# A change to a kernel

A Trainium2 kernel in Tile for eight cores. Each change is traced through the code before it is run; then its result is given, and at the end why.

## The inputs

From the reference program:

~~~python
kernel_name = 'mk_decoder_preln_d1_seqx_r8_6a9439'
~~~

The reference program's inputs, by name, type and shape, before any split over the cores:

~~~text
x: bfloat16 [4, 256, 128]
ctx_1024: bfloat16 [4, 64, 128]
L0_attn_w_qkv: bfloat16 [128, 384]
L0_attn_ln_w: bfloat16 [128]
L0_attn_w_proj: bfloat16 [128, 128]
L0_xattn_ln_gamma: bfloat16 [128]
L0_xattn_ln_beta: bfloat16 [128]
L0_xattn_w_q: bfloat16 [128, 1024]
L0_xattn_w_kv: bfloat16 [128, 2048]
L0_xattn_w_out: bfloat16 [1024, 128]
L0_xattn_b_out: bfloat16 [128]
L0_xattn_gate: bfloat16 [1]
L0_ffn_router_w: bfloat16 [16, 128]
L0_ffn_bias: bfloat16 [16]
L0_ffn_gate_w: bfloat16 [16, 128, 128]
L0_ffn_up_w: bfloat16 [16, 128, 128]
L0_ffn_down_w: bfloat16 [16, 128, 128]
L0_ffn_sh_gate_w: bfloat16 [128, 256]
L0_ffn_sh_up_w: bfloat16 [128, 256]
L0_ffn_sh_down_w: bfloat16 [256, 128]
~~~

## The kernel

This version passes the check below.

~~~python
import ml_dtypes
import numpy as np
import concourse.bass as bass
import concourse.tile as tile
from concourse import mybir
from concourse.libnrt import PhysicalAddress, logical_to_physical_core_id
from concourse.replica_groups import get_dma_mask_from_physical
DP = ("core_a", "core_b", "hbm")
F32 = mybir.dt.float32
F32R = mybir.dt.float32r
F16 = mybir.dt.float16
BF = mybir.dt.bfloat16
I32 = mybir.dt.int32
ALU = mybir.AluOpType
ACT = mybir.ActivationFunctionType
AX = mybir.AxisListType
def input_shard_spec():
    return {
        "x": (("core_a", "core_b"), "hbm", None),
        "ctx_1024": (("core_a", "core_b"), None, None),
    }
def _consts():
    p = np.arange(128)
    pos = p % 16 * 2 + p % 32 // 16
    mask_t = np.where(pos[:, None] > pos[None, :32], -1e30, 0.0)
    mask_s = np.where(pos[None, :32] > pos[:, None], -1e30, 0.0)
    ones_bd = (p[:, None] // 32 == (np.arange(128)[None, :] // 8) % 4).astype(np.float64)
    blk2 = (p[:, None] // 64 == np.arange(2)[None, :]).astype(np.float64)
    c = np.concatenate([mask_t, mask_s, ones_bd, blk2], axis=1)
    return np.ascontiguousarray(c.astype(ml_dtypes.bfloat16))
def kernel(tc: tile.TileContext, ins: dict, outs: list) -> None:
    nc = tc.nc
    sp = nc.sync
    P = 128
    cst = nc.inline_tensor(_consts(), name="kconsts")
    low = nc.inline_tensor(
        np.ascontiguousarray(np.broadcast_to(np.r_[-2.0 - np.arange(16) * 2.0**-19, 3e38], (128, 17)).astype(np.float32)), name="klow"
    )
    with tc.sbuf_pool(name="sb", bufs=1) as sb, tc.psum_pool(name="ps", bufs=1) as ps:
        def st(shape, dt, name):
            return sb.tile(list(shape), dt, name=name)
        def bank(i, shape, dt, name):
            return ps.tile(list(shape), dt, name=name, tag="b%d" % i)
        mine = st([P, 128], BF, "mine")
        near = st([P, 2, 2, 128], BF, "near")
        far = st([P, 2, 2, 128], BF, "far")
        ET = mybir.EngineType
        with tc.manual_schedule(engines={ET.PE, ET.DVE, ET.Activation, ET.Pool, ET.SP}):
            _body(tc, nc, ins, st, bank, cst, low, mine, (near, far))
        with tc.collective(replica_groups=[list(range(8))], shared_outs=[near[:], far[:]], sems=2) as cc:
            for arm in tc.SwitchCoreId([ET.Pool], n=128):
                r = arm.logical % 8
                phys = [logical_to_physical_core_id(arm.logical - r + k, arm.node_id_4) for k in range(8)]
                masks = [get_dma_mask_from_physical(k, phys[0]) for k in phys]
                to = PhysicalAddress.from_phys(phys[0], node_id=arm.node_id_4)
                land, sem = (near, cc.sems[0]) if r < 4 else (far, cc.sems[1])
                pieces = []
                for g in range(4):
                    for i in range(2):
                        o = 32 * g + 16 * i
                        d = 64 * (r % 2) + 16 * g
                        dst = bass.Dst(land[d:d + 16, r // 2 % 2, i, :], rid=to.rid, pnc=to.pnc, write_sem=sem.sem)
                        pieces.append(([bass.Src(mine[o:o + 16, :])], [dst]))
                cc.remote_dma_fused([bass.RemoteDMATransfer(dma_engine_mask=masks[r], pieces=pieces)])
                if r == 0:
                    for h, t in ((0, near), (1, far)):
                        cc.wait_inc(cc.sems[h], sum(bin(m).count("1") for m in masks[4 * h:4 * h + 4]), acquire=[t[:]])
        rows = outs[0][:, :, :].flatten_outer_dims().rearrange("(h s p i) f -> h p s (i f)", h=2, s=2, i=2)
        sp.dma_start(out=rows[0], in_=near[:].rearrange("p s i f -> p s (i f)"))
        sp.dma_start(out=rows[1], in_=far[:].rearrange("p s i f -> p s (i f)"))
def _body(tc, nc, ins, st, bank, cst, low, mine, landing):
    P = 128
    pe, act, dve, pool, sp = nc.tensor, nc.scalar, nc.vector, nc.gpsimd, nc.sync
    x_sb = st([P, 128], BF, "x_sb")
    wqkv = st([P, 384], BF, "wqkv")
    ctx = st([64, 128], BF, "ctx")
    cs_t = st([P, 194], BF, "cs_t")
    lnw = st([P, 128], BF, "lnw")
    wkv = st([P, 2048], BF, "wkv")
    wq2 = st([P, 1024], BF, "wq2")
    wp = st([P, 128], BF, "wp")
    wo2 = st([P, 8, 128], BF, "wo2")
    gb = st([P, 2], BF, "gb")
    gate = st([P, 1], BF, "gate")
    bo = st([P, 1], BF, "bo")
    rw = st([16, 128], BF, "rw")
    rbias = st([P, 16], BF, "rbias")
    masked = st([P, 17], F32, "masked")
    gw = st([P, 18, 128], BF, "gw")
    uw = st([P, 18, 128], BF, "uw")
    dw = st([P, 18, 128], BF, "dw")
    sp.dma_start(out=x_sb[:], in_=ins["x"][:, :, :].flatten_outer_dims())
    act.dma_start(out=wqkv[:], in_=ins["L0_attn_w_qkv"][:, :])
    sp.dma_start(out=ctx[:], in_=ins["ctx_1024"][:, :, :].flatten_outer_dims())
    act.dma_start(out=lnw[:], in_=ins["L0_attn_ln_w"][:].unsqueeze(0).broadcast_to([P, 128]))
    sp.dma_start(out=cs_t[:], in_=cst[:, :])
    sp.dma_start(out=wkv[:], in_=ins["L0_xattn_w_kv"][:, :])
    sp.dma_start(out=wq2[:], in_=ins["L0_xattn_w_q"][:, :])
    sp.dma_start(out=wp[:], in_=ins["L0_attn_w_proj"][:, :])
    sp.dma_start(out=wo2[:], in_=ins["L0_xattn_w_out"][:, :].rearrange("(j p) n -> p j n", p=128))
    sp.dma_start(out=bo[:], in_=ins["L0_xattn_b_out"][:].unsqueeze(1))
    sp.dma_start(out=gw[:, 16:18, :], in_=ins["L0_ffn_sh_gate_w"][:, :].rearrange("d (s f) -> d s f", s=2))
    sp.dma_start(out=uw[:, 16:18, :], in_=ins["L0_ffn_sh_up_w"][:, :].rearrange("d (s f) -> d s f", s=2))
    sp.dma_start(out=gw[:, 0:16, :], in_=ins["L0_ffn_gate_w"][:, :, :].rearrange("e d f -> d e f"))
    sp.dma_start(out=uw[:, 0:16, :], in_=ins["L0_ffn_up_w"][:, :, :].rearrange("e d f -> d e f"))
    sp.dma_start(out=dw[:, 16:18, :], in_=ins["L0_ffn_sh_down_w"][:, :].rearrange("(s f) d -> f s d", s=2))
    sp.dma_start(out=dw[:, 0:16, :], in_=ins["L0_ffn_down_w"][:, :, :].rearrange("e f d -> f e d"))
    ident_t = st([P, 128], BF, "ident")
    id16_t = st([P, 128], F16, "id16")
    onesf = st([P, 128], BF, "onesf")
    kh = st([P, 4, 136], F16, "kh")
    kl = st([P, 4, 136], F16, "kl")
    vh = st([P, 128], F16, "vh")
    sel = st([P, 4, 4, 32], F16, "sel")
    qh = st([P, 4, 160], F16, "qh")
    ql = st([P, 4, 160], F16, "ql")
    dve.memset(onesf[:], 1.0)
    pool.affine_select(
        out=ident_t[:], in_=onesf[:], pattern=[[-1, 128]], compare_op=ALU.is_equal, fill=0.0, base=0, channel_multiplier=1
    )
    pool.tensor_copy(id16_t[:], ident_t[:])
    ident, id16, ones = ident_t[:], id16_t[:], onesf[:]
    c5 = st([P, 4], F32, "c5")
    dve.memset(c5[:, 1:2], 1e-10)
    dve.memset(c5[:, 2:3], -0.5)
    perm = st([P, 128], BF, "perm")
    dve.tensor_copy(
        perm[:].rearrange("p (g i q) -> p g i q", g=4, i=2), ident.rearrange("p (g q i) -> p g i q", g=4, i=2)
    )
    for t in (kh, qh, kl, ql):
        dve.memset(t[:].rearrange("p a x -> p (a x)").bitcast(F32), 0.0)
    dve.tensor_copy(sel[:], id16_t[:].rearrange("p (g k) -> p g k", k=32).unsqueeze(2).broadcast_to([P, 4, 4, 32]))
    pool.dma_start(out=rw[:], in_=ins["L0_ffn_router_w"][:, :])
    pool.dma_start(out=gate[:], in_=ins["L0_xattn_gate"][:].unsqueeze(0).broadcast_to([P, 1]))
    pool.dma_start(out=gb[:, 0:1], in_=ins["L0_xattn_ln_gamma"][:].unsqueeze(1))
    pool.dma_start(out=gb[:, 1:2], in_=ins["L0_xattn_ln_beta"][:].unsqueeze(1))
    w2 = st([P, 128], F32, "w2")
    pool.tensor_tensor(out=w2[:], in0=lnw[:], in1=lnw[:], op=ALU.mult)
    pool.dma_start(out=rbias[:], in_=ins["L0_ffn_bias"][:].unsqueeze(0).broadcast_to([P, 16]))
    mask_t = cs_t[:, 0:32]
    mask_s = cs_t[:, 32:64]
    ones_bd = cs_t[:, 64:192]
    blk2 = cs_t[:, 192:194]
    act.preload_act_table_set("natural_log_exp_and_others")
    def kview(t):
        return t[:, :, 0:128].rearrange("p a (r e) -> p a r e", e=32)[:, :, :, 0:8]
    def qview(t):
        return t[:, :, 0:32]
    def kflat(t, a):
        return t[:].rearrange("p a x -> p (a x)")[:, a * 128:(a + 1) * 128]
    fill_rhs = ones.unsqueeze(1).broadcast_to([P, 2, 128])
    wcount = [0]
    def warm(n, b, m=128):
        t = bank(b, [P, 256], F32, "warm%d" % wcount[0])
        wcount[0] += 1
        for k in range(n):
            pe.matmul(t[0:m, :], ones[:, 0:m], fill_rhs, start=True, stop=True)
    warm(8, 7)
    xT_ps = bank(0, [P, 128], BF, "xT_ps")
    pe.transpose(xT_ps[:], x_sb[:], perm[:])
    xp = bank(3, [P, 128], F32, "xp")
    pe.matmul(xp[:], perm[:], x_sb[:], start=True, stop=True)
    warm(1, 7)
    xT = st([P, 128], BF, "xT")
    dve.tensor_copy(xT[:], xT_ps[:])
    cs_ps, csb, qkv = {}, {}, {}
    for c, o, cb, qb in (("k", 128, 2, 1), ("q", 0, 4, 5), ("v", 256, 6, 0)):
        cs_t2 = bank(cb, [P, 128], F32, "cs_" + c)
        qkv_t = bank(qb, [P, 128], F32, "qkv_" + c)
        cs_ps[c], qkv[c] = cs_t2, qkv_t
        pe.matmul(cs_t2[:], ones, wqkv[:, o:o + 128], start=True, stop=True)
        pe.matmul(qkv_t[:], xT[:], wqkv[:, o:o + 128], start=True, stop=True)
        csb[c] = st([P, 128], F32, "csb_" + c)
        act.copy(csb[c][:], cs_t2[:])
    cT_ps = bank(2, [P, 64], BF, "cT_ps")
    pe.transpose(cT_ps[:], ctx[:], ident[0:64, 0:64])
    cT = st([P, 64], BF, "cT")
    ST = [bank(3, [P, 256], F32, "STa"), bank(7, [P, 256], F32, "STb")]
    for t in ST:
        pe.matmul(t[:], ident, mask_t.unsqueeze(1).broadcast_to([P, 8, 32]), start=True, stop=False)
    warm(4, 4)
    stt = st([P, 6], F32, "stt")
    mv = st([P, 2], F32, "mv")
    nmu = st([P, 1], F32, "nmu")
    epsp = st([P, 1], F32, "epsp")
    kc = st([P, 128], F32, "kc")
    qc = st([P, 128], F32, "qc")
    vc = st([P, 128], F32, "vc")
    ss = st([P, 2], F32, "ss")
    ssq = st([P, 1], F32, "ssq")
    junk = st([P, 2, 128], F32, "junk")
    dve.bn_stats(stt[:], xp[:])
    dve.bn_aggr(mv[:], stt[:])
    dve.tensor_scalar(out=nmu[:], in0=mv[:, 0:1], scalar1=-1.0, scalar2=None, op0=ALU.mult)
    dve.tensor_scalar(out=epsp[:], in0=mv[:, 1:2], scalar1=1e-5, scalar2=1e-6, op0=ALU.add, op1=ALU.mult)
    dve.tensor_scalar(out=ss[:, 1:2], in0=mv[:, 1:2], scalar1=1e-5, scalar2=128.0 * (1.0 - 1e-6), op0=ALU.add, op1=ALU.mult)
    def center(dst, c):
        if c == "v":
            dve.scalar_tensor_tensor(out=dst[:], in0=csb[c][:], scalar=nmu[:], in1=qkv[c][:], op0=ALU.mult, op1=ALU.add)
        else:
            dve.scalar_tensor_tensor(
                out=dst[:], in0=csb[c][:], scalar=mv[:, 0:1], in1=qkv[c][:], op0=ALU.mult, op1=ALU.subtract
            )
    lnk = st([P, 2], F32, "lnk")
    lnq = st([P, 1], F32, "lnq")
    rk = st([P, 2], F32, "rk")
    rq = st([P, 1], F32, "rq")
    center(kc, "k")
    act.activation(out=junk[:, 1, :], in_=kc[:], func=ACT.Square, accum_out=ss[:, 0:1])
    center(qc, "q")
    dve.scalar_tensor_tensor(out=junk[:, 0, :], in0=qc[:], scalar=1.0, in1=qc[:], op0=ALU.mult, op1=ALU.mult, accum_out=ssq[:])
    act.activation(out=lnk[:], in_=ss[:], func=ACT.Ln, bias=epsp[:], scale=1.0 / 128)
    act.activation(out=lnq[:], in_=ssq[:], func=ACT.Ln, bias=epsp[:], scale=1.0 / 128)
    act.activation(out=rk[:], in_=lnk[:], func=ACT.Exp, scale=-0.5)
    act.activation(out=rq[:], in_=lnq[:], func=ACT.Exp, scale=-0.5)
    kw = st([P, 128], F32, "kw")
    center(vc, "v")
    dve.scalar_tensor_tensor(out=kw[:], in0=kc[:], scalar=float(8.0**-0.5), in1=w2[:], op0=ALU.mult, op1=ALU.mult)
    kr = "p (r a d) -> p a r d"
    qr = "p (r e) -> p r e"
    kw_v = kw[:].rearrange(kr, r=4, a=4)
    dve.tensor_scalar(out=kview(kh), in0=kw_v, scalar1=rk[:, 0:1], scalar2=None, op0=ALU.mult)
    act.activation(out=qview(qh), in_=qc[:].rearrange(qr, r=4), func=ACT.Copy, scale=rq[:])
    act.activation(out=vh[:], in_=vc[:], func=ACT.Copy, scale=rk[:, 1:2])
    kn = st([P, 128], F32, "kn")
    qn = st([P, 128], F32, "qn")
    dve.tensor_scalar(out=kn[:], in0=kw[:], scalar1=rk[:, 0:1], scalar2=None, op0=ALU.mult)
    dve.tensor_copy(cT[:], cT_ps[:])
    dve.tensor_tensor(out=kview(kl), in0=kn[:].rearrange(kr, r=4, a=4), in1=kview(kh), op=ALU.subtract)
    pool.tensor_tensor(out=qn[:], in0=qc[:], in1=rq[:].broadcast_to([P, 128]), op=ALU.mult)
    pool.tensor_tensor(out=qview(ql), in0=qn[:].rearrange(qr, r=4), in1=qview(qh), op=ALU.subtract)
    pool.dma_start(out=masked[:], in_=low[:, :])
    def gv(t):
        return t[:].rearrange("p g (a k) -> p a g k", k=32)
    def pv(t, o):
        return t[:, o:o + 4, :].rearrange("p a (g k) -> p a g k", k=32)
    S = [bank(1, [P, 256], F32, "Sa"), None]
    thk_ps = bank(0, [P, 4, 128], F16, "thk_ps")
    tlk_ps = bank(2, [P, 4, 128], F16, "tlk_ps")
    kTh = st([P, 4, 128], F16, "kTh")
    qTh = st([P, 4, 128], F16, "qTh")
    kTl = st([P, 4, 128], F16, "kTl")
    qTl = st([P, 4, 128], F16, "qTl")
    mask_s8 = mask_s.unsqueeze(1).broadcast_to([P, 8, 32])
    pe.matmul(S[0][:], ident, mask_s8, start=True, stop=False)
    thq_ps = bank(4, [P, 4, 128], F16, "thq_ps")
    def transpose4(dst, src):
        for a in range(4):
            pe.transpose(dst[:, a, :], kflat(src, a), id16)
    transpose4(thk_ps, kh)
    transpose4(thq_ps, qh)
    k2_ps = bank(5, [P, 8, 64], F32, "k2_ps")
    def k2_mm(lo, hi):
        for j in range(lo, hi):
            pe.matmul(k2_ps[:, j, :], wkv[:, 128 * j:128 * j + 128], cT[:], start=True, stop=True)
    k2_mm(0, 2)
    transpose4(tlk_ps, kl)
    tlq_ps = bank(6, [P, 4, 128], F16, "tlq_ps")
    transpose4(tlq_ps, ql)
    K2 = 5
    k2 = st([P, 8, 64], F16, "k2")
    v2 = st([P, 8, 64], F16, "v2")
    tg = st([P, 2], F32, "tg")
    bt = st([P, 1], F16, "bt")
    wsum = st([P, 1], F32, "wsum")
    wpc = st([P, 128], F16, "wpc")
    dve.tensor_copy(gv(kTh), pv(thk_ps, 0))
    dve.tensor_copy(gv(qTh), pv(thq_ps, 0))
    act.activation(out=tg[:, 0:1], in_=gate[:], func=ACT.Exp, scale=2.0)
    act.copy(gv(kTl), pv(tlk_ps, 0))
    dve.tensor_copy(gv(qTl), pv(tlq_ps, 0))
    S[1] = bank(0, [P, 256], F32, "Sb")
    pe.matmul(S[1][:], ident, mask_s8, start=True, stop=False)
    k2_mm(2, K2)
    act.activation(out=k2[:, 0:K2, :], in_=k2_ps[:, 0:K2, :], func=ACT.Copy, scale=0.125)
    def gcols(g):
        return slice(128 * (g % 2), 128 * (g % 2) + 128)
    def mm32(out, g, lhsT, rhs, stop):
        for a in range(4):
            o = slice(32 * a, 32 * a + 32)
            pe.matmul(out[o, gcols(g)], lhsT[:, g, o], rhs[:, g, :], start=False, stop=stop)
    for g in range(4):
        mm32(S[g // 2], g, qTh, kTh, g % 2 == 1)
    for kt, qt in ((kTh, qTh), (kTl, qTh), (kTh, qTl)):
        for g in range(4):
            mm32(ST[g // 2], g, kt, qt, False)
    act.activation(out=junk[:, 0, :], in_=wp[:], func=ACT.Copy, scale=-1.0 / 128, accum_out=wsum[:])
    act.activation(out=wpc[:], in_=wp[:], func=ACT.Identity, bias=wsum[:])
    vbh = st([P, 4, 128], F16, "vbh")
    vbh_ps = [bank(4, [P, 2, 128], F32, "vbh_ps0"), bank(2, [P, 2, 128], F32, "vbh_ps1")]
    def vbh_mm(i):
        for g in range(2):
            for a in range(4):
                pe.matmul(vbh_ps[i][32 * a:32 * a + 32, g, :], sel[:, 2 * i + g, a, :], vh[:], start=True, stop=True)
    def vbh_mask(i):
        dve.tensor_tensor(
            out=vbh[:, 2 * i:2 * i + 2, :], in0=vbh_ps[i][:], in1=ones_bd.unsqueeze(1).broadcast_to([P, 2, 128]), op=ALU.mult
        )
    nm = [st([P, 8], BF, "nm%d" % i) for i in range(2)]
    PT = [st([P, 2, 128], F16, "PT%d" % i) for i in range(2)]
    for i in range(2):
        dve.tensor_reduce(nm[i][:], S[i][:].rearrange("p (g k) -> p g k", k=32), axis=AX.X, op=ALU.max, negate=True)
        for g in range(2):
            for a in range(4):
                pe.matmul(
                    ST[i][32 * a:32 * a + 32, gcols(g)],
                    nm[i][:, 4 * g + a:4 * g + a + 1].broadcast_to([P, 32]),
                    ident,
                    start=False,
                    stop=(g == 1),
                )
        act.activation(out=PT[i][:].rearrange("p g c -> p (g c)"), in_=ST[i][:], func=ACT.Exp)
        if i == 0:
            vbh_mm(0)
        else:
            for j in range(K2, 8):
                for a in range(4):
                    o = 128 * j + 32 * a
                    pe.matmul(k2_ps[32 * a:32 * a + 32, j, :], wkv[:, o:o + 32], cT[:], start=True, stop=True)
            act.activation(out=k2[:, K2:8, :], in_=k2_ps[:, K2:8, :], func=ACT.Copy, scale=0.125)
    vbh_mm(1)
    wqT_ps = bank(1, [P, 4, 128], BF, "wqT_ps")
    wqT2_ps = bank(6, [P, 4, 128], BF, "wqT2_ps")
    wqT = st([P, 8, 128], BF, "wqT")
    def wq_t(lo, hi):
        for j in range(lo, hi):
            pe.transpose((wqT_ps, wqT2_ps)[j // 4][:, j % 4, :], wq2[:, 128 * j:128 * j + 128], ident)
    L_ps = [bank(0, [P, 64], F32, "L_ps0"), bank(4, [P, 64], F32, "L_ps1")]
    lnL = st([P, 128], F32, "lnL")
    rL = st([P, 128], F32, "rL")
    def l_mm(i):
        for r in range(4):
            pe.matmul(
                L_ps[i][32 * r:32 * r + 32, :],
                ones_bd[:, 32 * r:32 * r + 32],
                PT[i][:, :, 32 * r:32 * r + 32],
                start=True,
                stop=True,
            )
        act.activation(out=lnL[:, 64 * i:64 * i + 64], in_=L_ps[i][:], func=ACT.Ln)
    wq_t(0, 2)
    l_mm(0)
    l_mm(1)
    wq_t(2, 4)
    for i in range(2):
        act.activation(out=rL[:, 64 * i:64 * i + 64], in_=lnL[:, 64 * i:64 * i + 64], func=ACT.Exp, scale=-1.0)
    dve.tensor_scalar(out=tg[:, 0:1], in0=tg[:, 0:1], scalar1=1.0, scalar2=None, op0=ALU.add)
    dve.reciprocal(tg[:, 1:2], tg[:, 0:1])
    vbh_mask(0)
    dve.tensor_scalar(out=tg[:, 0:1], in0=tg[:, 1:2], scalar1=-2.0, scalar2=1.0, op0=ALU.mult, op1=ALU.add)
    vbh_mask(1)
    dve.tensor_copy(wqT[:, 0:4, :], wqT_ps[:])
    yT = bank(3, [P, 128], F32, "yT")
    for g in range(4):
        for r in range(4):
            o = yT[32 * r:32 * r + 32, 32 * g:32 * g + 32]
            pe.matmul(o, vbh[:, g, 32 * r:32 * r + 32], PT[g // 2][:, g % 2, 32 * r:32 * r + 32], start=True, stop=True)
    x1t = bank(5, [P, 128], F32, "x1")
    x1 = x1t[:]
    pe.matmul(x1, perm[:], x_sb[:], start=True, stop=False, skip_group_check=True)
    wq_t(4, 8)
    v2_ps = bank(7, [P, 8, 64], F32, "v2_ps")
    for j in range(8):
        pe.matmul(v2_ps[:, j, :], wkv[:, 1024 + 128 * j:1024 + 128 * j + 128], cT[:], start=True, stop=True)
    idr = st([P, 128], F32R, "idr")
    pool.tensor_copy(idr[:], ident)
    cm = st([P, 128], BF, "cm")
    pool.tensor_scalar(out=cm[:], in0=ident, scalar1=-1.0 / 128, scalar2=None, op0=ALU.add)
    gbf = st([P, 2], F32, "gbf")
    pool.tensor_copy(gbf[:], gb[:])
    beta = st([P, 1], F16, "beta")
    pool.tensor_copy(beta[:], gb[:, 1:2])
    gs = st([P, 8], F32, "gs")
    pool.memset(gs[:, 4:8], -3e38)
    s63 = st([P, 9], F32, "s6c")
    pool.memset(s63[:, 6:8], 0.0)
    pool.memset(s63[:, 8:9], 128.0 * 1e-5)
    th1 = st([P, 17], F32, "th1")
    pool.memset(th1[:, 16:17], 2e-20)
    for t in landing:
        pool.memset(t[:].rearrange("p s i f -> p (s i f)").bitcast(F32), 0.0)
    yn = st([P, 128], F16, "yn")
    dve.tensor_tensor(out=yn[:], in0=yT[:], in1=rL[:], op=ALU.mult)
    dve.tensor_copy(wqT[:, 4:8, :], wqT2_ps[:])
    G = st([P, 2, 512], F16, "G")
    U = st([P, 2, 4, 128], F16, "U")
    gps = [bank(2, [P, 8, 64], F32, "gp0"), bank(0, [P, 8, 64], F32, "gp1")]
    def g_mm(hf):
        for j in range(4 * hf, 4 * hf + 4):
            for par in range(2):
                pe.matmul(
                    gps[par][:, j, :], wqT[64 * par:64 * par + 64, j, :], k2[64 * par:64 * par + 64, j, :], start=True, stop=True
                )
    x1T_t = bank(3, [P, 144], F32, "x1T")
    x1T = x1T_t[:, 0:128]
    pe.matmul(x1T, cm[:], xT[:], start=True, stop=False, skip_group_check=True)
    pe.matmul(x1T, wpc[:], yn[:], start=False, stop=True, skip_group_check=True)
    pe.matmul(x1, yn[:], wp[:], start=False, stop=True, skip_group_check=True)
    xg = st([P, 128], F32, "xg")
    rwT_ps = bank(1, [P, 16], BF, "rwT_ps")
    pe.transpose(rwT_ps[:], rw[:], ident[0:16, 0:16])
    rwT = st([P, 16], BF, "rwT")
    g_mm(0)
    g_mm(1)
    seen = st([P, 12], F32, "seen")
    touched = [0]
    def touch(src):
        i = touched[0]
        touched[0] += 1
        dve.tensor_copy(seen[:, i:i + 1], src)
    def layer_stats(src, tag):
        s6 = st([P, 6], F32, "s6" + tag)
        m2 = st([P, 2], F32, "m2" + tag)
        dve.bn_stats(s6[:], src)
        dve.bn_aggr(m2[:], s6[:])
        return m2
    pool.tensor_scalar(out=bt[:], in0=bo[:], scalar1=tg[:, 0:1], scalar2=None, op0=ALU.mult)
    sq = st([P, 128], BF, "sq")
    var_ps = bank(4, [P, 128], F32, "var_ps")
    rB2 = st([P, 128], F32, "rB2")
    ln2 = st([P, 128], F32, "ln2")
    act.activation(out=sq[:], in_=x1T, func=ACT.Square)
    act.activation(out=xg[:], in_=x1T, func=ACT.Copy, scale=gbf[:, 0:1])
    act.activation(out=rwT[:], in_=rwT_ps[:], func=ACT.Copy, scale=0.5)
    pe.matmul(var_ps[:], ones, sq[:], start=True, stop=True)
    dve.tensor_copy(v2[:], v2_ps[:])
    ups = [bank(6, [P, 4, 128], F32, "up0"), bank(7, [P, 4, 128], F32, "up1")]
    for par in range(2):
        for j in range(8):
            h2 = j % 2
            pe.matmul(
                ups[par][64 * h2:64 * h2 + 64, j // 2, :],
                v2[64 * par:64 * par + 64, j, :],
                wo2[64 * par:64 * par + 64, j, :],
                start=True,
                stop=True,
            )
    dve.tensor_copy(G[:, 0, :], gps[0][:].rearrange("p j k -> p (j k)"))
    act.activation(out=ln2[:], in_=var_ps[:], func=ACT.Ln, bias=c5[:, 1:2], scale=(1.0 + 1e-5) / 128)
    act.activation(out=rB2[:], in_=ln2[:], func=ACT.Exp, scale=-0.5)
    act.copy(G[:, 1, :], gps[1][:].rearrange("p j k -> p (j k)"))
    xnT = st([P, 128], F16, "xnT")
    dve.tensor_tensor(out=xnT[:], in0=rB2[:], in1=xg[:], op=ALU.mult)
    mv2 = layer_stats(x1, "b")
    xnB = st([P, 128], F16, "xnB")
    act.activation(out=xnB[:], in_=xnT[:], func=ACT.Identity, bias=gbf[:, 1:2])
    act.activation(out=U[:, 0, :, :], in_=ups[0][:], func=ACT.Copy, scale=tg[:, 0:1])
    S2a = [bank(1, [P, 256], F32, "S2a0"), bank(0, [P, 256], F32, "S2a1")]
    bias2 = st([P, 4, 2, 4], F32, "bias2")
    bias2v = bias2[:].rearrange("p g d e -> p g (d e)")
    for d in range(2):
        pool.tensor_scalar(
            out=bias2[:, :, d, :], in0=rbias[:].rearrange("p (g e) -> p g e", e=4), scalar1=2.0, scalar2=1.0, op0=ALU.mult, op1=ALU.add
        )
    ST2 = [None] * 4
    def st2_bank(q, b):
        t = bank(b, [P, 2, 128], F32, "ST2_%d" % q)
        ST2[q] = t[:]
    st2_bank(0, 2)
    def st2_mm(q, rhs, first):
        for k in range(2):
            o = 256 * (q % 2) + 128 * k
            pe.matmul(ST2[q][:, k, :], G[:, q // 2, o:o + 128], rhs, start=first and k == 0, stop=False)
    def st2_mm64(q, rhs, first):
        for k in range(2):
            for h2 in range(2):
                o = 256 * (q % 2) + 128 * k + 64 * h2
                pe.matmul(
                    ST2[q][64 * h2:64 * h2 + 64, k, :], G[:, q // 2, o:o + 64], rhs, start=first and k == 0, stop=False
                )
    beta_b = beta[:].broadcast_to([P, 128])
    def s2a_mm(i, lhsT, first):
        pe.matmul(S2a[i][:], lhsT, G[:, 0, 256 * i:256 * i + 256], start=first, stop=not first)
    s2a_mm(0, beta_b, True)
    pe.matmul(x1T_t[:, 128:144], ones, rwT[:], start=False, stop=True, skip_group_check=True)
    st2_mm(0, beta_b, True)
    pe.matmul(x1T, id16, bt[:].broadcast_to([P, 128]), start=False, stop=False, skip_group_check=True)
    s2a_mm(0, xnT[:], False)
    s2a_mm(1, beta_b, True)
    s2a_mm(1, xnT[:], False)
    st2_mm(0, xnT[:], False)
    S2b = bank(4, [P, 512], F32, "S2b")
    pe.matmul(S2b[:], xnB[:], G[:, 1, :], start=True, stop=True)
    pe.matmul(x1, bt[:].broadcast_to([P, 128]), id16, start=False, stop=False, skip_group_check=True)
    S2 = [S2a[0][:], S2a[1][:], S2b[:, 0:256], S2b[:, 256:512]]
    nrs = st([P, 16], F32, "nrs")
    act.activation(out=nrs[:], in_=x1T_t[:, 128:144], func=ACT.Copy, scale=-1.0)
    nm2 = [st([P, 4], BF, "nm2_%d" % q) for q in range(4)]
    PT2 = [st([P, 2, 128], F16, "PT2_%d" % q)[:] for q in range(4)]
    rl = [st([P, 4], F16, "rl_%d" % q)[:] for q in range(4)]
    PN = [st([P, 2, 128], F16, "PN_%d" % q) for q in range(4)]
    l_ps = [None] * 4
    rlB = [None] * 4
    LB = [2, 6, 4, 1]
    def row_max(q):
        dve.tensor_reduce(nm2[q][:], S2[q].rearrange("p (h k) -> p h k", k=64), axis=AX.X, op=ALU.max, negate=True)
    def sub_max(q):
        for j in range(4):
            h2 = j % 2
            pe.matmul(
                ST2[q][64 * h2:64 * h2 + 64, j // 2, :],
                nm2[q][:, j:j + 1].broadcast_to([P, 64]),
                ident,
                start=False,
                stop=(j >= 2),
            )
    def denominators_mm(q):
        l_ps[q] = bank(LB[q], [P, 4], F32, "l_ps%d" % q)
        for k in range(2):
            for th2 in range(2):
                pe.matmul(
                    l_ps[q][64 * th2:64 * th2 + 64, 2 * k:2 * k + 2],
                    PT2[q][:, k, 64 * th2:64 * th2 + 64],
                    blk2,
                    start=True,
                    stop=True,
                )
    def recip(q):
        with nc.allow_low_precision(reason="fp16 softmax denominators"):
            dve.reciprocal(rl[q], l_ps[q][:])
    def spread(q):
        rlB[q] = bank(LB[q], [P, 2, 128], F16, "rlB%d" % q)
        for j in range(4):
            h2 = j % 2
            pe.transpose(rlB[q][64 * h2:64 * h2 + 64, j // 2, :], rl[q][:, j:j + 1].broadcast_to([P, 64]), id16)
    def norm_p(q):
        dve.tensor_tensor(out=PN[q][:], in0=rlB[q][:], in1=PT2[q], op=ALU.mult)
    def exp_p(q):
        act.activation(out=PT2[q], in_=ST2[q], func=ACT.Exp)
    row_max(0)
    sub_max(0)
    exp_p(0)
    st2_bank(1, 6)
    st2_mm64(1, xnB[:], True)
    row_max(1)
    st2_bank(2, 1)
    st2_mm64(2, xnB[:], True)
    sub_max(1)
    exp_p(1)
    st2_bank(3, 0)
    st2_mm64(3, xnB[:], True)
    row_max(2)
    row_max(3)
    lgm2 = st([P, 16], F16, "lgm2")
    dve.tensor_scalar(out=lgm2[:], in0=nrs[:], scalar1=mv2[:, 0:1], scalar2=-1.0, op0=ALU.mult, op1=ALU.mult)
    sub_max(2)
    exp_p(2)
    denominators_mm(0)
    sub_max(3)
    exp_p(3)
    act.activation(out=U[:, 1, :, :], in_=ups[1][:], func=ACT.Copy, scale=tg[:, 0:1])
    act.preload_act_table_set("silu_and_others")
    denominators_mm(1)
    recip(0)
    recip(1)
    spread(0)
    def u_mm(q, ks=(0, 1)):
        for k in ks:
            for h in range(2):
                pe.matmul(
                    x1t[64 * h:64 * h + 64, :],
                    PN[q][:, k, 64 * h:64 * h + 64],
                    U[:, q // 2, 2 * (q % 2) + k, :],
                    start=False,
                    stop=(q == 3 and k == 1),
                    skip_group_check=True,
                )
    def uT_mm(q, ks=(0, 1)):
        for k in ks:
            for h in range(2):
                pe.matmul(
                    x1T_t[64 * h:64 * h + 64, 0:128],
                    U[:, q // 2, 2 * (q % 2) + k, 64 * h:64 * h + 64],
                    PN[q][:, k, :],
                    start=False,
                    stop=(q == 3 and k == 1),
                    skip_group_check=True,
                )
    denominators_mm(2)
    recip(2)
    norm_p(0)
    denominators_mm(3)
    spread(1)
    recip(3)
    norm_p(1)
    spread(2)
    norm_p(2)
    u_mm(0, (0,))
    spread(3)
    norm_p(3)
    u_mm(0, (1,))
    u_mm(1)
    uT_mm(0)
    u_mm(2)
    uT_mm(1, (0,))
    u_mm(3)
    uT_mm(1, (1,))
    uT_mm(2)
    uT_mm(3)
    mv3 = st([P, 2], F32, "m2c")
    xh = st([P, 128], BF, "xh")
    xl = st([P, 128], BF, "xl")
    dve.bn_stats(s63[:, 0:6], x1)
    act.copy(xh[:], x1T)
    dve.bn_aggr(mv3[:], s63[:])
    rstd3 = st([P, 1], F32R, "rstd3")
    pool.tensor_tensor(out=rstd3[:], in0=mv3[:, 1:2], in1=c5[:, 2:3], op=ALU.pow)
    lgm3 = st([P, 16], F16, "lgm3")
    act.activation(out=lgm3[:], in_=nrs[:], func=ACT.Copy, scale=mv3[:, 0:1])
    dmur = st([P, 1], F16, "dmur")
    dve.tensor_tensor(out=dmur[:], in0=mv2[:, 0:1], in1=mv3[:, 0:1], op=ALU.subtract)
    dve.tensor_tensor(out=xl[:], in0=x1T, in1=xh[:], op=ALU.subtract)
    warm(3, 7)
    lg = bank(4, [P, 16], F32, "lg")
    pe.matmul(lg[:], id16, lgm2[:], start=True, stop=False)
    pe.matmul(lg[:], xh[:], rwT[:], start=False, stop=False)
    pe.matmul(lg[:], id16, lgm3[:], start=False, stop=False)
    pe.matmul(lg[:], xl[:], rwT[:], start=False, stop=True)
    pe.matmul(x1T, dmur[:].broadcast_to([P, 128]), id16, start=False, stop=True, skip_group_check=True)
    xc = st([P, 128], F32, "xc")
    rB3 = bank(0, [P, 128], F32, "rB3")
    pe.matmul(rB3[:], rstd3[:].broadcast_to([P, 128]), idr[:], start=True, stop=True)
    th = st([P, 16], F32, "th")
    act.activation(out=th[:], in_=lg[:], func=ACT.Tanh, scale=rstd3[:].bitcast(F32))
    dve.tensor_copy(xc[:], x1T)
    touch(rB3[:, 0:1])
    warm(3, 7)
    hT = st([P, 128], BF, "hT")
    s2 = st([P, 4, 2, 4], F32, "s2")
    thv = th[:].rearrange("p (g e) -> p g e", e=4)
    pool.tensor_tensor(out=s2[:], in0=thv.unsqueeze(2).broadcast_to([P, 4, 2, 4]), in1=bias2[:], op=ALU.add)
    dve.tensor_tensor(out=hT[:], in0=rB3[:], in1=xc[:], op=ALU.mult)
    grp = [(16, 2), (0, 4), (4, 4), (8, 4), (12, 4)]
    GB = [3, 1, 2, 1, 2]
    UB = [3, 6, 7, 0, 1]
    gp_t, up_t, sg_t, a1_t, us_t, a2_t = [{} for _ in range(6)]
    def gate_mm(i):
        e0, n = grp[i]
        if i == 0:
            both = bank(3, [P, 4, 128], F32, "gups0")
            gp_t[0], up_t[0] = both[:, 0:2, :], both[:, 2:4, :]
        else:
            gp_t[i] = bank(GB[i], [P, n, 128], F32, "gps%d" % i)
        for k in range(n):
            pe.matmul(gp_t[i][:, k, :], gw[:, e0 + k, :], hT[:], start=True, stop=True)
    def up_mm(i):
        e0, n = grp[i]
        if i > 0:
            up_t[i] = bank(UB[i], [P, n, 128], F32, "ups%d" % i)
        for k in range(n):
            pe.matmul(up_t[i][:, k, :], uw[:, e0 + k, :], hT[:], start=True, stop=True)
    def cols(t, lo, hi):
        return t[:].rearrange("p k c -> p (k c)")[:, lo:hi]
    def silu(i):
        sg_t[i] = st([P, grp[i][1], 128], BF, "sg%d" % i)
        act.activation(out=sg_t[i][:], in_=gp_t[i][:], func=ACT.Silu)
    def up_copy(i):
        us_t[i] = st([P, grp[i][1], 128], BF, "us%d" % i)
        act.copy(us_t[i][:], up_t[i][:])
    def a1(i, eng):
        a1_t[i] = st([P, grp[i][1], 128], BF, "a1%d" % i)
        eng.tensor_tensor(out=a1_t[i][:], in0=us_t[i][:] if i in us_t else up_t[i][:], in1=sg_t[i][:], op=ALU.mult)
    s2f = s2[:].rearrange("p g d e -> p g (d e)")
    pr = st([P, 4, 6], F32, "pr")
    dve.tensor_scalar(out=th1[:, 0:16], in0=th[:], scalar1=1.0, scalar2=None, op0=ALU.add)
    dve.tensor_tensor(out=pr[:, :, 0:4], in0=s2f[:, :, 0:4], in1=s2f[:, :, 1:5], op=ALU.add)
    dve.tensor_tensor(out=pr[:, :, 4:6], in0=s2f[:, :, 0:2], in1=s2f[:, :, 2:4], op=ALU.add)
    dve.tensor_reduce(gs[:, 0:4], pr[:], axis=AX.X, op=ALU.max)
    sg_t[1] = st([P, 4, 128], BF, "sg1")
    for h in range(2):
        gph = bank([1, 4][h], [P, 2, 128], F32, "gps1%d" % h)
        for k in range(2):
            pe.matmul(gph[:, k, :], gw[:, 2 * h + k, :], hT[:], start=True, stop=True)
        act.activation(out=sg_t[1][:, 2 * h:2 * h + 2, :], in_=gph[:], func=ACT.Silu)
    up1 = []
    def up1_mm(h):
        t = bank([0, 6][h], [P, 2, 128], F32, "ups1%d" % h)
        up1.append(t)
        for k in range(2):
            pe.matmul(t[:, k, :], uw[:, 2 * h + k, :], hT[:], start=True, stop=True)
    up1_mm(0)
    gate_mm(2)
    silu(2)
    up1_mm(1)
    up_mm(2)
    us_t[2] = st([P, 4, 128], BF, "us2")
    act.copy(cols(us_t[2], 128, 512), cols(up_t[2], 128, 512))
    a1_t[2] = st([P, 4, 128], BF, "a12")
    gate_mm(3)
    silu(3)
    gate_mm(0)
    up_mm(0)
    a1_t[1] = st([P, 4, 128], BF, "a11")
    def a1_piece(lo, hi):
        h = lo // 256
        dve.tensor_tensor(
            out=cols(a1_t[1], lo, hi), in0=cols(up1[h], lo - 256 * h, hi - 256 * h), in1=cols(sg_t[1], lo, hi), op=ALU.mult
        )
    t8 = st([P, 8], F32, "t8")
    dve.max(t8[:], gs[:])
    gm = st([P, 4], I32, "gm")
    dve.tensor_scalar(out=gm[:], in0=gs[:, 0:4], scalar1=t8[:, 1:2], scalar2=None, op0=ALU.is_ge)
    a1_piece(0, 64)
    dve.copy_predicated(
        masked[:, 0:16].rearrange("p (g e) -> p g e", e=4), gm[:].unsqueeze(2).broadcast_to([P, 4, 4]), s2f[:, :, 0:4]
    )
    a1_piece(64, 128)
    e8 = st([P, 8], F32, "e8")
    dve.max(e8[:], masked[:, 0:16])
    a1_piece(128, 192)
    tw = st([P, 17], BF, "tw")
    tws = st([P, 1], F32, "tws")
    dve.scalar_tensor_tensor(out=tw[:], in0=masked[:], scalar=e8[:, 3:4], in1=th1[:], op0=ALU.is_ge, op1=ALU.mult, accum_out=tws[:])
    tws04 = st([P, 1], F32, "tws04")
    pool.tensor_scalar(out=tws04[:], in0=tws[:], scalar1=0.4, scalar2=None, op0=ALU.mult)
    pool.tensor_tensor(out=cols(a1_t[2], 128, 512), in0=cols(us_t[2], 128, 512), in1=cols(sg_t[2], 128, 512), op=ALU.mult)
    cB = [None] * 5
    def spread_cw(g, b):
        cB[g] = bank(b, [P, 4, 128], BF, "cB%d" % g)
        for k in range(4):
            e = 4 * g - 4 + k
            pe.transpose(cB[g][:, k, :], tw[:, e:e + 1].broadcast_to([P, 128]), ident)
    def down(i, src, acc, first, last):
        e0, n = grp[i]
        for k in range(n):
            pe.matmul(acc, src[:, k, :], dw[:, e0 + k, :], start=first and k == 0, stop=last and k == n - 1, skip_group_check=True)
    spread_cw(1, 4)
    up_mm(3)
    a1_piece(192, 256)
    a1_piece(256, 512)
    dve.tensor_tensor(out=cols(a1_t[2], 0, 128), in0=cols(up_t[2], 0, 128), in1=cols(sg_t[2], 0, 128), op=ALU.mult)
    silu(0)
    up_copy(0)
    a1(0, pool)
    gate_mm(4)
    silu(4)
    spread_cw(2, 6)
    up_mm(4)
    up_copy(4)
    xs = st([P, 128], F32R, "xs")
    routed = bank(7, [P, 128], F32, "routed")
    def a2(i, lo=0, hi=4):
        if lo == 0:
            a2_t[i] = st([P, 4, 128], BF, "a2%d" % i)
        dve.tensor_tensor(out=a2_t[i][:, lo:hi, :], in0=cB[i][:, lo:hi, :], in1=a1_t[i][:, lo:hi, :], op=ALU.mult)
    rtw = st([P, 1], F32, "rtw")
    a2(1)
    spread_cw(3, 4)
    a1(3, dve)
    a2(2)
    spread_cw(4, 0)
    down(0, a1_t[0], x1, False, True)
    down(1, a2_t[1], routed[:], True, False)
    act.activation(out=xs[:], in_=x1, func=ACT.Copy, scale=tws04[:])
    down(2, a2_t[2], routed[:], False, False)
    a2(3)
    a1_t[4] = st([P, 4, 128], BF, "a14")
    pool.tensor_tensor(out=a1_t[4][:, 3, :], in0=us_t[4][:, 3, :], in1=sg_t[4][:, 3, :], op=ALU.mult)
    dve.tensor_tensor(out=a1_t[4][:, 0:3, :], in0=us_t[4][:, 0:3, :], in1=sg_t[4][:, 0:3, :], op=ALU.mult)
    touch(cB[4][:, 3, 0:1])
    dve.reciprocal(rtw[:], tws04[:])
    a2(4, 0, 3)
    a2(4, 3, 4)
    for k in range(4):
        if k == 3:
            pe.matmul(routed[:], idr[:], xs[:], start=False, stop=False, skip_group_check=True)
        pe.matmul(routed[:], a2_t[3][:, k, :], dw[:, grp[3][0] + k, :], start=False, stop=False, skip_group_check=True)
    down(4, a2_t[4], routed[:], False, True)
    dve.tensor_tensor(out=mine[:], in0=routed[:], in1=rtw[:].broadcast_to([P, 128]), op=ALU.mult)
~~~

## The check

Each version is built for the chip and then run in the instruction-level simulator with its race detector on. The run must end, and the outputs must be finite and agree with the reference within bounds. A version can fail by a data race, a semaphore race, a deadlock, NaN or inf, wrong values, a read of memory that it has not written, or a refusal by the build. The simulator fills memory that was never written with NaN and refuses most reads of bytes that still belong to an earlier tile. Tile gives a tile its slot at its first write; tiles of one tag take their slots in the order in which the code first writes them, while other ready work may be reordered; a deadlock over slots is found when the kernel is built.

## Change 1, to the kernel above

~~~diff
--- before.py
+++ after.py
@@ -121,7 +121,11 @@
     pool.tensor_copy(id16_t[:], ident_t[:])
     ident, id16, ones = ident_t[:], id16_t[:], onesf[:]
     c5 = st([P, 4], F32, "c5")
-    dve.memset(c5[:, 1:2], 1e-10)
+    eps2 = st([P, 2], BF, "eps2")
+    eps_v = 1e-10 / (1.0 + 1e-5)
+    eps_h = float(np.float32(ml_dtypes.bfloat16(eps_v)))
+    dve.memset(eps2[:, 0:1], eps_h)
+    dve.memset(eps2[:, 1:2], eps_v - eps_h)
     dve.memset(c5[:, 2:3], -0.5)
     perm = st([P, 128], BF, "perm")
     dve.tensor_copy(
@@ -350,15 +354,17 @@
     dve.tensor_scalar(out=tg[:, 0:1], in0=tg[:, 1:2], scalar1=-2.0, scalar2=1.0, op0=ALU.mult, op1=ALU.add)
     vbh_mask(1)
     dve.tensor_copy(wqT[:, 0:4, :], wqT_ps[:])
-    yT = bank(3, [P, 128], F32, "yT")
+    yT = bank(2, [P, 128], F32, "yT")
     for g in range(4):
         for r in range(4):
             o = yT[32 * r:32 * r + 32, 32 * g:32 * g + 32]
             pe.matmul(o, vbh[:, g, 32 * r:32 * r + 32], PT[g // 2][:, g % 2, 32 * r:32 * r + 32], start=True, stop=True)
     x1t = bank(5, [P, 128], F32, "x1")
     x1 = x1t[:]
-    pe.matmul(x1, perm[:], x_sb[:], start=True, stop=False, skip_group_check=True)
     wq_t(4, 8)
+    var_ps = bank(4, [P, 128], F32, "var_ps")
+    for k in range(2):
+        pe.matmul(var_ps[:], ones, eps2[:, k:k + 1].broadcast_to([P, 128]), start=(k == 0), stop=False)
     v2_ps = bank(7, [P, 8, 64], F32, "v2_ps")
     for j in range(8):
         pe.matmul(v2_ps[:, j, :], wkv[:, 1024 + 128 * j:1024 + 128 * j + 128], cT[:], start=True, stop=True)
@@ -379,6 +385,9 @@
     pool.memset(th1[:, 16:17], 2e-20)
     for t in landing:
         pool.memset(t[:].rearrange("p s i f -> p (s i f)").bitcast(F32), 0.0)
+    x1T_t = bank(3, [P, 144], F32, "x1T")
+    x1T = x1T_t[:, 0:128]
+    pe.matmul(x1T, cm[:], xT[:], start=True, stop=False, skip_group_check=True)
     yn = st([P, 128], F16, "yn")
     dve.tensor_tensor(out=yn[:], in0=yT[:], in1=rL[:], op=ALU.mult)
     dve.tensor_copy(wqT[:, 4:8, :], wqT2_ps[:])
@@ -391,14 +400,9 @@
                 pe.matmul(
                     gps[par][:, j, :], wqT[64 * par:64 * par + 64, j, :], k2[64 * par:64 * par + 64, j, :], start=True, stop=True
                 )
-    x1T_t = bank(3, [P, 144], F32, "x1T")
-    x1T = x1T_t[:, 0:128]
-    pe.matmul(x1T, cm[:], xT[:], start=True, stop=False, skip_group_check=True)
     pe.matmul(x1T, wpc[:], yn[:], start=False, stop=True, skip_group_check=True)
-    pe.matmul(x1, yn[:], wp[:], start=False, stop=True, skip_group_check=True)
     xg = st([P, 128], F32, "xg")
     rwT_ps = bank(1, [P, 16], BF, "rwT_ps")
-    pe.transpose(rwT_ps[:], rw[:], ident[0:16, 0:16])
     rwT = st([P, 16], BF, "rwT")
     g_mm(0)
     g_mm(1)
@@ -416,13 +420,14 @@
         return m2
     pool.tensor_scalar(out=bt[:], in0=bo[:], scalar1=tg[:, 0:1], scalar2=None, op0=ALU.mult)
     sq = st([P, 128], BF, "sq")
-    var_ps = bank(4, [P, 128], F32, "var_ps")
     rB2 = st([P, 128], F32, "rB2")
     ln2 = st([P, 128], F32, "ln2")
     act.activation(out=sq[:], in_=x1T, func=ACT.Square)
     act.activation(out=xg[:], in_=x1T, func=ACT.Copy, scale=gbf[:, 0:1])
-    act.activation(out=rwT[:], in_=rwT_ps[:], func=ACT.Copy, scale=0.5)
-    pe.matmul(var_ps[:], ones, sq[:], start=True, stop=True)
+    pe.matmul(var_ps[:], ones, sq[:], start=False, stop=True)
+    pe.matmul(x1, perm[:], x_sb[:], start=True, stop=False, skip_group_check=True)
+    pe.matmul(x1, yn[:], wp[:], start=False, stop=True, skip_group_check=True)
+    pe.transpose(rwT_ps[:], rw[:], ident[0:16, 0:16])
     dve.tensor_copy(v2[:], v2_ps[:])
     ups = [bank(6, [P, 4, 128], F32, "up0"), bank(7, [P, 4, 128], F32, "up1")]
     for par in range(2):
@@ -436,8 +441,9 @@
                 stop=True,
             )
     dve.tensor_copy(G[:, 0, :], gps[0][:].rearrange("p j k -> p (j k)"))
-    act.activation(out=ln2[:], in_=var_ps[:], func=ACT.Ln, bias=c5[:, 1:2], scale=(1.0 + 1e-5) / 128)
+    act.activation(out=ln2[:], in_=var_ps[:], func=ACT.Ln, scale=(1.0 + 1e-5) / 128)
     act.activation(out=rB2[:], in_=ln2[:], func=ACT.Exp, scale=-0.5)
+    act.activation(out=rwT[:], in_=rwT_ps[:], func=ACT.Copy, scale=0.5)
     act.copy(G[:, 1, :], gps[1][:].rearrange("p j k -> p (j k)"))
     xnT = st([P, 128], F16, "xnT")
     dve.tensor_tensor(out=xnT[:], in0=rB2[:], in1=xg[:], op=ALU.mult)
~~~

### Trace

1. The diff, in order.
 - Setup: the memset of `c5[:, 1:2]` goes. New `eps2` [128,2] bf16 holds `eps_h` and `eps_v - eps_h`.
 - `yT` moves from tag b3 to b2.
 - The first `x1` matmul (b5) leaves its early place.
 - `var_ps` (b4) is now created after `wq_t(4, 8)` and gets two `eps2` matmuls.
 - `x1T_t` (b3) and its `cm` matmul move above `yn`.
 - The `x1` `yn` matmul and the `rwT_ps` transpose (b1) leave their places.
 - The `sq` matmul becomes `start=False`; the two `x1` matmuls and the transpose follow it.
 - `ln2` loses its bias; the `rwT` activation moves after `rB2`.

2. `eps2` operands. Both columns are written by VectorE memsets before any use, and the matmul reads `eps2[:, k:k+1].broadcast_to([P, 128])` for k = 0 and 1, so nothing unwritten is read. The moving operand is bf16 in SBUF, 128 columns wide with step 0; the stationary operand is `ones`, bf16. Column 1 starts 2 bytes in, a multiple of the element size, which the Trainium skill's SBUF page requires. `float(np.float32(ml_dtypes.bfloat16(eps_v)))` is an ordinary number. Legal on each count.

3. Is `c5[:, 1:2]` still read? Its only reader was the `ln2` bias, now gone. The remaining use is `in1=c5[:, 2:3]` in the `rstd3` power, and `dve.memset(c5[:, 2:3], -0.5)` stays. The unwritten columns have no reader.

4. Arithmetic of the new epsilon. Each `eps2` matmul sums 128 equal rows, giving 128·eps_h and then 128·(eps_v − eps_h), about 128·eps_v together. The `sq` matmul adds the sum of squares Q. The activation forms (Q + 128·eps_v)·(1 + 1e-5)/128 = Q·(1 + 1e-5)/128 + eps_v·(1 + 1e-5). With eps_v = 1e-10/(1 + 1e-5), the last term is 1e-10, which is what the old bias added. The second bf16 column carries the rounding residue, so the leftover error is far below 1e-10. A Ln without a bias already stands in `l_mm`, and `scale` is an immediate. The values agree.

5. Accumulation in `var_ps`. Flags run start=True (k=0), start=False (k=1), then start=False, stop=True with `sq`. The PSUM page says a first matmul clears the written-bits of the 2 KiB bank over the quadrants written, and a later one adds where the bit is set. All three matmuls write [128,128], four quadrants and the same columns, so the adds land. Could another start in bank 4 clear the bits between? b4 users around it are `L_ps1` (before) and `S2b` (after). `v2_ps` is b7, `x1T_t` b3, `gps` b2 and b0. No matmul in bank 4 intervenes, and `ln2` reads only after the stopping matmul.

6. Slot order on b4: `vbh_ps0`, `L_ps1`, `var_ps`, `S2b`. The earlier first write of `var_ps` waits for the Ln on `L_ps[1]`. That Ln is on ScalarE before the `rL` exponentials and needs only `l_mm(1)`, already ahead on the tensor queue. `L_ps1` in turn waits for `vbh_mask(0)`, whose VectorE predecessors need neither `L_ps1` nor anything later on the tensor queue. `S2b` waits for `ln2`, which needs `sq`, earlier on the tensor queue. No cycle.

7. `yT` on b2. The b2 sequence is now `tlk_ps`, `vbh_ps1`, `yT`, `gp0`, `ST2_0`. `vbh_ps1` is read last by `vbh_mask(1)`, which `yT` needs through `vbh` anyway. In the loop, g=0, r=0 writes partitions 0–31, columns 0–31; g=1, r=2 writes partitions 64–95, columns 32–63; g=3, r=3 ends at partition 127, column 127. Each is a complete single matmul, so clearing bits loses no data, and all 128×128 are filled. The next user, `gp0`, is first written in `g_mm(0)`, behind the `wpc` matmul that needs `yn`, so the reader of `yT` has finished. Closed by `in0=yT[:]` preceding `g_mm(0)`.

8. `x1T_t` on b3 now follows `STa` directly. `STa` is released by the i = 0 `exp` into `PT[0]`, which is long past. The `cm` matmul reads `cm`, written by `pool.tensor_scalar(out=cm[:]...)` earlier in the code, and `xT`. Can it meet the VectorE read of `yT` in one bank? `yT` lives in bank 2 now and `x1T_t` in bank 3, so this overlap is what the move allows without collision. Between the `cm` start and the `wpc` add, no other matmul is issued to bank 3. Columns 128–143 keep clear bits, so the later `ones`·`rwT` matmul with start=False overwrites there, as needed.

9. `x1` on b5. The previous tenant `k2_ps` is released by the two `k2` activations. The moved pair is `perm`/`x_sb` with start=True, then `yn`/`wp`. Does anyone read or add to `x1` sooner? `layer_stats(x1, "b")` is after the pair, as is the `bt` matmul. `perm`, `x_sb`, `yn` and `wp` are single persistent tiles not overwritten. Order holds.

10. `rwT_ps` on b1: `wqT_ps`, `rwT_ps`, `S2a0`. The transpose waits for the copy of `wqT[:, 0:4, :]`, done before `yn`. ScalarE now runs `sq`, `xg`, `ln2`, `rB2`, `rwT`, `G[:, 1]`. Is there a loop? `ln2` needs the `sq` matmul, and the transpose follows it on the tensor queue without needing `ln2`; then `rwT` proceeds. `S2a0` first writes at `s2a_mm(0, beta_b, True)`, after `ups`, waiting for `rwT`. The `ups` matmuls need `v2` and `wo2`, and their banks 6 and 7 are freed by VectorE copies of `wqT2_ps` and `v2_ps`. VectorE's `v2` copy needs only earlier matmuls. `rwT` is first consumed by the `x1T_t[:, 128:144]` matmul, after its activation. No wait points backwards.

11. Python names: `var_ps` and `x1T` are bound before their first use, `rwT_ps` before its transpose, and `cm` before the moved matmul. SBUF growth is one tiny tile, so no sum is needed.

12. Weighing. No placement creates a cycle, no zero region is cleared inside a live group, and the epsilon is algebraically preserved. The riskiest new access is the long-open group in `var_ps`, closed by bank 4 having no other tenant between `L_ps1` and `S2b`, and by the `sq` matmul carrying `start=False, stop=True`. The forecast is a pass; what remains is some unseen builder rule.

Verdict before the run: it passes the check (chance of passing: 93 in 100).

### Result

The version passed the check.

## Why change 1 passed

A near version deadlocked:

~~~text
concourse.bass_interp.DeadlockException: Deadlock detected!
Tile ST2_0_585 (needed by I-588, InstMatmult from kernel.py::469) is waiting for a slot of tag 'b2' of pool 'ps' (bufs=1); all of that tag's slots are held by x1T_507.
If the tiles on a line above must be live at the same time, raise bufs= for their tag or give some of them another tag.
Core 0, ins I-589, InstMatmult from kernel.py::469 deadlocked waiting for instruction I-588, InstMatmult from kernel.py::469 to start in instruction I-589
Core 0, ins I-590, InstMatmult from kernel.py::483 deadlocked waiting for instruction I-589, InstMatmult from kernel.py::469 to start in instruction I-590
[cut]
~~~

From that version to this one:

~~~diff
--- before.py
+++ after.py
@@ -355,5 +355,5 @@
     vbh_mask(1)
     dve.tensor_copy(wqT[:, 0:4, :], wqT_ps[:])
-    yT = bank(3, [P, 128], F32, "yT")
+    yT = bank(2, [P, 128], F32, "yT")
     for g in range(4):
         for r in range(4):
@@ -386,5 +386,5 @@
     for t in landing:
         pool.memset(t[:].rearrange("p s i f -> p (s i f)").bitcast(F32), 0.0)
-    x1T_t = bank(2, [P, 144], F32, "x1T")
+    x1T_t = bank(3, [P, 144], F32, "x1T")
     x1T = x1T_t[:, 0:128]
     pe.matmul(x1T, cm[:], xT[:], start=True, stop=False, skip_group_check=True)
@@ -394,5 +394,5 @@
     G = st([P, 2, 512], F16, "G")
     U = st([P, 2, 4, 128], F16, "U")
-    gps = [bank(3, [P, 8, 64], F32, "gp0"), bank(0, [P, 8, 64], F32, "gp1")]
+    gps = [bank(2, [P, 8, 64], F32, "gp0"), bank(0, [P, 8, 64], F32, "gp1")]
     def g_mm(hf):
         for j in range(4 * hf, 4 * hf + 4):
~~~

The risky placement is the long-lived `x1T_t`. It is opened by the `cm` matmul and still needed by the `uT_mm` calls, `xl`, the `dmur` matmul and `dve.tensor_copy(xc[:], x1T)`. Every pool tag has `bufs=1`, so no later tile of its tag can be written until those uses end.

In the near version `x1T_t` was on b2 and `gp0` on b3. `st2_bank(0, 2)` puts `ST2_0` on b2 too. The message says `ST2_0_585`, needed by matmul I-588, waits for a slot held by `x1T_507`. I-589 waits for I-588 to start, and I-590 for I-589. I-588 is the first write of `ST2_0`, which the code makes in `st2_mm(0, beta_b, True)`. `x1T`'s release needs `uT_mm` work, which depends on `PN` and so on the softmax that reads `ST2`: a cycle.

Here `bank(3, [P, 144], F32, "x1T")` prevents it. On b3 the tile before is `STa`, read last by the exponential into `PT[0]`; the next is `gups0` in `gate_mm(0)`, whose `hT` needs `xc`. `gp0` had to leave b3 as well, because `g_mm(0)` runs while `x1T_t` is alive. On b2 it ends with the copy into `G[:, 0, :]`, which `ST2_0` needs anyway.

The one-slot rule comes from `bufs=1` and the message. The pass settles nothing about the chip.

The trace in hindsight. The forecast was right. No step is stated falsely. Steps 7 and 8 decided most of it: they traced b2 as `yT`, `gp0`, `ST2_0` and b3 as `STa`, then `x1T_t`.

The gap is that, for the slot, step 8 checked only the tile before `x1T_t`, not the next b3 tenant `gups0` or the last read into `xc`. Step 12 then claimed no placement creates a cycle with that half unshown, and picked `var_ps` as riskiest, while the near version's run shows the live danger was `x1T_t`'s slot.

The result settles the doubt left in step 12 about an unseen builder rule, and agrees with steps 4 and 5 on the epsilon sum and the open group, within the check's bounds.

To carry over. When a change moves a PSUM tile to another one-slot tag or opens it earlier, list the next tile of that tag and check that its first write does not precede work the moved tile's last reader needs.
